# A change to a kernel

A Trainium2 kernel in raw Bass. Each change is traced through the code before it is run; then its result is given, and at the end why.

## The inputs

From the reference program:

~~~python
kernel_name = 'mk_cond_resid_d2_seqx_r4_b7c9f4'
_drawn_inputs = setup_inputs
def setup_inputs(seed: int=0):
    np.random.seed(seed)
    _w = jnp.asarray
    def _rec_inputs():
        import jax
        import jax.numpy as jnp
        _rk = jax.random.key(seed)
        x = -0.000125 + 0.9999 * jax.random.normal(jax.random.fold_in(_rk, 1), (32, 256, 256), jnp.float32)
        _lenS = 256 - jax.random.randint(jax.random.fold_in(_rk, 7), (32,), 0, max(1, 256 // 4) + 1, jnp.int32)
        _lenS2 = 256 - jax.random.randint(jax.random.fold_in(_rk, 8), (32,), 0, max(1, 256 // 4) + 1, jnp.int32)
        cond_1024 = 0.00782532 + 1.00527 * jax.random.normal(jax.random.fold_in(_rk, 11), (32, 256), jnp.float32)
        return (x, cond_1024)
    x, cond_1024 = _rec_inputs()
    def _L0_cond_setup():
        import jax, jax.numpy as jnp
        import numpy as np
        INV_SQRT2 = 0.7071067811865476
        key = jax.random.key(seed)
        k1, k2, k3, k4 = jax.random.split(key, 4)
        B, N, d = (8, 1024, 256)
        scale = 1.0 / np.sqrt(d)
        return {'v': jax.random.normal(k1, (B, N, d), dtype=jnp.float32), 'q_pool': jax.random.normal(k2, (B, d), dtype=jnp.float32), 'W1': jax.random.normal(k3, (d, d), dtype=jnp.float32) * scale, 'b1': jnp.zeros((d,), dtype=jnp.float32), 'W2': jax.random.normal(k4, (d, d), dtype=jnp.float32) * scale, 'b2': jnp.zeros((d,), dtype=jnp.float32)}
    _L0_cond_all = _L0_cond_setup()
    _L0_cond_in = {k: v for k, v in _L0_cond_all.items() if k in ('W1', 'b1', 'W2', 'b2')}
    del _L0_cond_all
    def _L1_cond_setup():
        import jax, jax.numpy as jnp
        import numpy as np
        N, T, D, H = (64, 128, 256, 256)
        key = jax.random.key(seed)
        k1, k2, k3, k4 = jax.random.split(key, 4)
        x = jax.random.normal(k1, (N, T, D), dtype=jnp.float32)
        h0 = jax.random.normal(k2, (N, H), dtype=jnp.float32)
        Wx = jax.random.normal(k3, (D, H), dtype=jnp.float32) / np.sqrt(D)
        Wh = jax.random.normal(k4, (H, H), dtype=jnp.float32) / np.sqrt(H)
        b = jnp.zeros((H,), dtype=jnp.float32)
        return {'x': x, 'h0': h0, 'Wx': Wx, 'Wh': Wh, 'b': b}
    _L1_cond_all = _L1_cond_setup()
    _L1_cond_in = {k: v for k, v in _L1_cond_all.items() if k in ('Wx', 'Wh', 'b')}
    del _L1_cond_all
    return {'x': x, 'cond_1024': cond_1024, 'L0_cond_W1': _L0_cond_in['W1'], 'L0_cond_b1': _L0_cond_in['b1'], 'L0_cond_W2': _L0_cond_in['W2'], 'L0_cond_b2': _L0_cond_in['b2'], 'L1_cond_Wx': _L1_cond_in['Wx'], 'L1_cond_Wh': _L1_cond_in['Wh'], 'L1_cond_b': _L1_cond_in['b']}
def setup_inputs(seed=0):
    import zlib
    import numpy as np
    out = dict(_drawn_inputs(seed))
    spreads = {'L0_cond_b1': (0.0, 0.8), 'L0_cond_b2': (0.0, 0.8), 'L1_cond_b': (0.0, 0.475)}
    factors = {}
    for name, (base, spread) in spreads.items():
        noise = np.random.default_rng([zlib.crc32(name.encode()), seed]).standard_normal(out[name].shape)
        drawn = base * np.exp(spread * noise) if base else spread * noise
        out[name] = jnp.asarray(drawn.astype(out[name].dtype))
    for name, factor in factors.items():
        out[name] = (out[name] * factor).astype(out[name].dtype)
    return out
~~~

## The kernel

This version passes the check below.

~~~python
from contextlib import ExitStack
import concourse.bass as bass
from concourse import mybir
F32 = mybir.dt.float32
BF16 = mybir.dt.bfloat16
F16 = mybir.dt.float16
ALU = mybir.AluOpType
ACT = mybir.ActivationFunctionType
P = 128
DMA = 16
F16_MAX = 65504.0
def build(nc, x, cond, w1, w2, wx, wh, b_cols, b_rows, out):
    D, T, B = x.shape
    HALVES = D // P
    CS = 16
    CHUNKS = T // CS
    N = CS * B
    PIECES = 8
    assert (B, D, T, HALVES) == (32, 256, 256, 2)
    x_view = x.rearrange("(k p) t b -> p k (t b)", p=P)
    out_view = out.rearrange("(k p) t b -> p k (t b)", p=P)
    with ExitStack() as ctx:
        def sb(name, shape, dt=F32):
            return ctx.enter_context(nc.sbuf_tensor(name, shape, dt))
        def sem(name):
            return ctx.enter_context(nc.semaphore(name))
        w1_t = sb("w1_t", [P, HALVES, D])
        w2_t = sb("w2_t", [P, HALVES, D])
        wx_sb = sb("wx_sb", [P, HALVES, D])
        wh_sb = sb("wh_sb", [P, HALVES, D])
        q_t = sb("q_t", [P, HALVES, B])
        bias = sb("bias", [P, 2 * HALVES])
        half_b2 = sb("half_b2", [P, HALVES])
        ones = sb("ones", [P, 512], BF16)
        wh_a = sb("wh_a", [P, HALVES, D], F16)
        wh_b = sb("wh_b", [P, HALVES, D], BF16)
        wh_c = sb("wh_c", [P, HALVES, D], BF16)
        wh_rest = sb("wh_rest", [P, HALVES, D])
        wh_last = sb("wh_last", [P, HALVES, D])
        BR = 65
        b_in = sb("b_in", [BR, D])
        b_hi = sb("b_hi", [BR, D], BF16)
        b_rest = sb("b_rest", [BR, D])
        b_mid = sb("b_mid", [BR, D], BF16)
        b_last = sb("b_last", [BR, D])
        b_split = sb("b_split", [P, D], BF16)
        z = sb("z", [P, HALVES, B])
        tanh_z = sb("tanh_z", [P, HALVES, B])
        silu2 = sb("silu2", [P, HALVES, B])
        g_t = sb("g_t", [P, HALVES, B])
        x1 = sb("x1", [P, HALVES, T * B])
        h_t = sb("h_t", [P, HALVES, T * B])
        h1 = sb("h1", [P, 2, HALVES, B], F16)
        h2 = sb("h2", [P, 2, HALVES, B], F16)
        pre = [[ctx.enter_context(nc.psum_tensor(f"pre_{s}{e}", [P, CS // 2, HALVES, B], F32)) for e in range(2)]
               for s in range(2)]
        z_ps = [ctx.enter_context(nc.psum_tensor(f"z_ps_{m}", [P, 512], F32)) for m in range(HALVES)]
        warm_ps = ctx.enter_context(nc.psum_tensor("warm_ps", [P, 512], F32))
        cond_loaded = sem("cond_loaded")
        bias_loaded = sem("bias_loaded")
        b_loaded = sem("b_loaded")
        w1_loaded = sem("w1_loaded")
        w2_loaded = sem("w2_loaded")
        wx_loaded = sem("wx_loaded")
        wh_loaded = sem("wh_loaded")
        x_loaded = [sem(f"x_loaded_{c}") for c in range(CHUNKS)]
        ones_ready = sem("ones_ready")
        half_b2_ready = sem("half_b2_ready")
        b_step = sem("b_step")
        b_split_ready = sem("b_split_ready")
        wh_a_ready = sem("wh_a_ready")
        wh_step = sem("wh_step")
        wh_split = sem("wh_split")
        z1_product = sem("z1_product")
        z2_product = sem("z2_product")
        z_ready = sem("z_ready")
        tanh_z1_ready = sem("tanh_z1_ready")
        tanh_z2_ready = sem("tanh_z2_ready")
        silu_ready = sem("silu_ready")
        g_ready = sem("g_ready")
        x1_ready = sem("x1_ready")
        pre_ready = sem("pre_ready")
        h1_ready = sem("h1_ready")
        h_ready = [sem(f"h_ready_{m}") for m in range(HALVES)]
        h2_ready = [sem(f"h2_ready_{m}") for m in range(HALVES)]
        out_ready = sem("out_ready")
        out_stored = sem("out_stored")
        STORES = [(c * CS, CS) for c in range(CHUNKS - 1)] + [(T - 16, 8), (T - 8, 4), (T - 4, 4)]
        block = ctx.enter_context(nc.Block())
        @block.sync
        def _(sp):
            sp.dma_start(w1_t[:], w1.rearrange("(k p) n -> p k n", p=P)).then_inc(w1_loaded, DMA)
            sp.dma_start(b_in[:], b_rows).then_inc(b_loaded, DMA)
            for c in range(CHUNKS):
                sp.dma_start(x1[:, :, c * N:(c + 1) * N], x_view[:, :, c * N:(c + 1) * N])\
                    .then_inc(x_loaded[c], DMA)
                if c == 0:
                    sp.dma_start(wx_sb[:], wx.rearrange("(k p) n -> p k n", p=P)).then_inc(wx_loaded, DMA)
            for first, steps in STORES:
                sp.wait_ge(out_ready, (first + steps) // 2)
                cols = slice(first * B, (first + steps) * B)
                sp.dma_start(out_view[:, :, cols], h_t[:, :, cols]).then_inc(out_stored, DMA)
            sp.wait_ge(out_stored, DMA * len(STORES))
        @block.gpsimd
        def _(pool):
            nc.gpsimd.memset(b_split[:], 0.0).then_inc(b_step, 1)
            pool.wait_ge(wh_a_ready, 1)
            nc.gpsimd.tensor_tensor(wh_rest[:], wh_sb[:], wh_a[:], ALU.subtract).then_inc(wh_step, 1)
            pool.wait_ge(wh_step, 1)
            nc.gpsimd.tensor_copy(wh_b[:], wh_rest[:]).then_inc(wh_step, 1)
            pool.wait_ge(wh_step, 2)
            nc.gpsimd.tensor_tensor(wh_last[:], wh_rest[:], wh_b[:], ALU.subtract).then_inc(wh_step, 1)
            pool.wait_ge(wh_step, 3)
            nc.gpsimd.tensor_copy(wh_c[:], wh_last[:]).then_inc(wh_split, 1)
        @block.scalar
        def _(act):
            act.dma_start(q_t[:], cond.rearrange("(k p) b -> p k b", p=P)).then_inc(cond_loaded, DMA)
            act.dma_start(bias[:], b_cols).then_inc(bias_loaded, DMA)
            act.dma_start(w2_t[:], w2.rearrange("(k p) n -> p k n", p=P)).then_inc(w2_loaded, DMA)
            act.dma_start(wh_sb[:], wh.rearrange("(k p) n -> p k n", p=P)).then_inc(wh_loaded, DMA)
            act.wait_ge(z_ready, HALVES)
            nc.scalar.activation(tanh_z[:], z[:], ACT.Tanh, scale=0.5).then_inc(tanh_z1_ready, 1)
            act.wait_ge(half_b2_ready, 1)
            for m in range(HALVES):
                act.wait_ge(z2_product, m + 1)
                done = nc.scalar.activation(tanh_z[:, m, :], z_ps[m][:, B:2 * B], ACT.Tanh,
                                            bias=half_b2[:, m:m + 1], scale=0.25)
            done.then_inc(tanh_z2_ready, 1)
            for t in range(T):
                s, slot, pos = t % CS, t // CS % 2, t % CS // 2
                z_t = pre[slot][s % 2][:, pos, :, :]
                act.wait_ge(pre_ready, t + 1)
                if t < T - 1:
                    nc.scalar.activation(h1[:, t % 2, :, :], z_t, ACT.Tanh).then_inc(h1_ready, 1)
                for m in range(HALVES):
                    nc.scalar.activation(h_t[:, m, t * B:(t + 1) * B], z_t[:, m, :], ACT.Tanh)\
                        .then_inc(h_ready[m], 1)
        @block.tensor
        def _(pe):
            def warm_up(n):
                for _ in range(n):
                    nc.tensor.matmul(warm_ps[:, 0:256], ones[:, 0:P], ones[:, 0:256], start=True, stop=True)
            def gate_layer(layer, w_t, operand, product):
                for m in range(HALVES):
                    for k in range(HALVES):
                        done = nc.tensor.matmul(z_ps[m][:, layer * B:(layer + 1) * B], w_t[:, k, m * P:(m + 1) * P],
                                                operand[:, k, :], start=(k == 0), stop=(k == HALVES - 1))
                    done.then_inc(product, 1)
            def lay_bias(c, e, m, opens=True):
                nc.tensor.matmul(pre[c % 2][e][:, :, m, :], b_split[:, m * P:(m + 1) * P], ones[:, 0:CS // 2 * B],
                                 start=(opens and m == 0), stop=False, skip_group_check=True)
            def lay_input(c, k, e, m, part):
                steps = slice(part * CS // 4, (part + 1) * CS // 4)
                moving = x1[:, k, c * N:(c + 1) * N].rearrange("p (s e b) -> p s e b", e=2, b=B)[:, steps, e, :]
                return nc.tensor.matmul(pre[c % 2][e][:, steps, m, :], wx_sb[:, k, m * P:(m + 1) * P], moving,
                                        start=False, stop=False, skip_group_check=True)
            def recur(t, k, m, weights, h_part, start=False, stop=False):
                s = t % CS
                return nc.tensor.matmul(pre[t // CS % 2][s % 2][:, s // 2, m, :], weights[:, k, m * P:(m + 1) * P],
                                        h_part, start=start, stop=stop, skip_group_check=True)
            pe.wait_ge(ones_ready, 1)
            warm_up(18)
            pe.wait_ge(cond_loaded, DMA)
            pe.wait_ge(w1_loaded, DMA)
            gate_layer(0, w1_t, q_t, z1_product)
            pe.wait_ge(wh_loaded, DMA)
            for k in range(HALVES):
                for m in range(HALVES):
                    recur(0, k, m, wh_sb, q_t[:, k, :], start=(k == m == 0))
            pe.wait_ge(silu_ready, 1)
            pe.wait_ge(w2_loaded, DMA)
            gate_layer(1, w2_t, silu2, z2_product)
            pe.wait_ge(b_split_ready, 1)
            lay_bias(0, 0, 0, opens=False)
            lay_bias(0, 0, 1)
            lay_bias(0, 1, 0)
            lay_bias(0, 1, 1)
            pe.wait_ge(wx_loaded, DMA)
            for k in range(HALVES):
                pe.wait_ge(x1_ready, k + 1)
                for m in range(HALVES):
                    done = lay_input(0, k, 0, m, 0)
            done.then_inc(pre_ready, 1)
            def fill_first(t):
                if t == 0:
                    for k in range(HALVES):
                        pe.wait_ge(x1_ready, HALVES + k + 1)
                        for m in range(HALVES):
                            lay_input(0, k, 1, m, 0)
                elif t <= 4:
                    k, e = (t - 1) // 2, (t - 1) % 2
                    pe.wait_ge(x1_ready, 4 + 2 * e + k + 1)
                    for m in range(HALVES):
                        lay_input(0, k, e, m, 1)
                elif t in (5, 6):
                    lay_bias(1, t - 5, 0)
                    lay_bias(1, t - 5, 1)
                elif t >= 8:
                    if t == 8:
                        pe.wait_ge(x1_ready, 2 * PIECES)
                    for n in (2 * (t - 8), 2 * (t - 8) + 1):
                        lay_input(1, n // 8, n // 4 % 2, n // 2 % 2, n % 2)
            def fill(t):
                c, s = t // CS, t % CS
                if c == 0:
                    fill_first(t)
                elif c < CHUNKS - 1:
                    if s == 0:
                        pe.wait_ge(x1_ready, PIECES * (c + 2))
                    if s in (0, 2, 4, 6):
                        lay_bias(c + 1, s // 4, s // 2 % 2)
                    if s >= 1:
                        lay_nth(c + 1, s - 1)
                    if s == CS - 1:
                        lay_nth(c + 1, s)
                else:
                    warm_up(2)
            def lay_nth(c, n):
                lay_input(c, n // 2 % 2, n // 8, n // 4 % 2, n % 2)
            for t in range(T):
                if t > 0:
                    h1_last, h2_last = h1[:, (t - 1) % 2, :, :], h2[:, (t - 1) % 2, :, :]
                    pe.wait_ge(h1_ready, t)
                    if t == 1:
                        pe.wait_ge(wh_split, 1)
                    for k in range(HALVES):
                        for m in range(HALVES):
                            for weights in (wh_a, wh_b, wh_c):
                                recur(t, k, m, weights, h1_last[:, k, :])
                    for k in range(HALVES):
                        pe.wait_ge(h2_ready[k], t)
                        for m in range(HALVES):
                            done = recur(t, k, m, wh_a, h2_last[:, k, :], stop=(k == HALVES - 1))
                    done.then_inc(pre_ready, 1)
                fill(t)
        @block.vector
        def _(dve):
            def scale_apart(k, e, part):
                steps = slice(part * CS // 4, (part + 1) * CS // 4)
                cols = x1[:, k, 0:N].rearrange("p (s e b) -> p s e b", e=2, b=B)[:, steps, e, :]
                nc.vector.tensor_tensor(cols, cols, g_t[:, k, :].unsqueeze(1).to_broadcast([P, CS // 4, B]), ALU.mult)\
                    .then_inc(x1_ready, 1)
            def scale(c, n):
                if n == 0:
                    dve.wait_ge(x_loaded[c], DMA)
                k, first = n // 4, c * N + n % 4 * P
                cols = x1[:, k, first:first + P].rearrange("p (s b) -> p s b", b=B)
                nc.vector.tensor_tensor(cols, cols, g_t[:, k, :].unsqueeze(1).to_broadcast([P, CS // 4, B]), ALU.mult)\
                    .then_inc(x1_ready, 1)
            def add_out(t):
                cols = slice(t * B, (t + 2) * B)
                nc.vector.tensor_tensor(h_t[:, :, cols], h_t[:, :, cols], x1[:, :, cols], ALU.add)\
                    .then_inc(out_ready, 1)
            nc.vector.memset(ones[:], 1.0).then_inc(ones_ready, 1)
            dve.wait_ge(bias_loaded, DMA)
            nc.vector.tensor_scalar(half_b2[:], bias[:, HALVES:2 * HALVES], 0.5, None, ALU.mult)\
                .then_inc(half_b2_ready, 1)
            dve.wait_ge(b_loaded, DMA)
            nc.vector.tensor_copy(b_hi[:], b_in[:]).then_inc(b_step, 1)
            dve.wait_ge(b_step, 2)
            nc.vector.tensor_tensor(b_rest[:], b_in[:], b_hi[:], ALU.subtract).then_inc(b_step, 1)
            dve.wait_ge(b_step, 3)
            nc.vector.tensor_copy(b_mid[:], b_rest[:]).then_inc(b_step, 1)
            dve.wait_ge(b_step, 4)
            nc.vector.tensor_tensor(b_last[:], b_rest[:], b_mid[:], ALU.subtract).then_inc(b_step, 1)
            nc.vector.tensor_copy(b_split[0:1, :], b_hi[0:1, :]).then_inc(b_split_ready, 1)
            nc.vector.tensor_copy(b_split[32:33, :], b_mid[32:33, :]).then_inc(b_split_ready, 1)
            dve.wait_ge(b_step, 5)
            nc.vector.tensor_copy(b_split[64:65, :], b_last[64:65, :]).then_inc(b_split_ready, 1)
            for m in range(HALVES):
                dve.wait_ge(z1_product, m + 1)
                nc.vector.tensor_scalar(z[:, m, :], z_ps[m][:, 0:B], bias[:, m:m + 1], None, ALU.add)\
                    .then_inc(z_ready, 1)
            dve.wait_ge(tanh_z1_ready, 1)
            nc.vector.scalar_tensor_tensor(out=silu2[:], in0=tanh_z[:], scalar=1.0, in1=z[:],
                                           op0=ALU.add, op1=ALU.mult).then_inc(silu_ready, 1)
            dve.wait_ge(wh_loaded, DMA)
            nc.vector.tensor_scalar(wh_a[:], wh_sb[:], F16_MAX, -F16_MAX, ALU.min, ALU.max).then_inc(wh_a_ready, 1)
            dve.wait_ge(tanh_z2_ready, 1)
            nc.vector.tensor_scalar(g_t[:], tanh_z[:], 0.5, 2.5, ALU.mult, ALU.add).then_inc(g_ready, 1)
            dve.wait_ge(g_ready, 1)
            dve.wait_ge(x_loaded[0], DMA)
            for part in range(2):
                for e in range(2):
                    for k in range(HALVES):
                        scale_apart(k, e, part)
            for t in range(T):
                c, s = t // CS, t % CS
                for m in range(HALVES if t < T - 1 else 0):
                    dve.wait_ge(h_ready[m], t + 1)
                    nc.vector.tensor_tensor(h2[:, t % 2, m, :], h_t[:, m, t * B:(t + 1) * B], h1[:, t % 2, m, :],
                                            ALU.subtract).then_inc(h2_ready[m], 1)
                if c == 0:
                    if s < PIECES:
                        scale(1, s)
                    else:
                        scale(2, s - PIECES)
                elif s % 2 == 1 and c + 2 < CHUNKS:
                    scale(c + 2, s // 2)
                if t % 2 == 0 and t >= 2:
                    add_out(t - 2)
            for m in range(HALVES):
                dve.wait_ge(h_ready[m], T)
            add_out(T - 2)
def kernel(**inputs):
    import numpy as np
    import concourse.bacc as bacc
    from concourse.bass_utils import run_bass_kernel_spmd
    b1, b2, b = (np.asarray(inputs[n]) for n in ("L0_cond_b1", "L0_cond_b2", "L1_cond_b"))
    b_rows = np.zeros((65, b.size), b.dtype)
    b_rows[0::32] = b
    laid = {
        "x": np.transpose(inputs["x"], (2, 1, 0)),
        "cond": np.transpose(inputs["cond_1024"]),
        "w1": np.transpose(inputs["L0_cond_W1"]),
        "w2": np.transpose(inputs["L0_cond_W2"]),
        "wx": inputs["L1_cond_Wx"],
        "wh": inputs["L1_cond_Wh"],
        "b_cols": np.concatenate([b1.reshape(-1, P), b2.reshape(-1, P)]).T,
        "b_rows": b_rows,
    }
    nc = bacc.Bacc("TRN2", target_bir_lowering=False, num_devices=1)
    arrays, args = {}, []
    for name, a in laid.items():
        a = np.ascontiguousarray(a)
        arrays[f"in_{name}"] = a
        args.append(nc.dram_tensor(f"in_{name}", a.shape, mybir.dt.from_np(a.dtype), kind="ExternalInput").ap())
    args.append(nc.dram_tensor("out_dram", laid["x"].shape, F32, kind="ExternalOutput").ap())
    build(nc, *args)
    r = run_bass_kernel_spmd(nc, [arrays], core_ids=[0])
    return np.ascontiguousarray(np.transpose(r.results[0]["out_dram"], (2, 1, 0)))
~~~

## The check

Each version is built for the chip and then run in the instruction-level simulator with its race detector on. The run must end, and the outputs must be finite and agree with the reference within bounds. A version can fail by a data race, a semaphore race, a deadlock, NaN or inf, wrong values, a read of memory that it has not written, or a refusal by the build. The simulator fills memory that was never written with NaN and refuses most reads of bytes that still belong to an earlier tile. The race detector takes semaphore waits and drains, with what follows from them, as order. Queue order serves between TensorE's matmuls and transposes, except in the row-tile case below; on another engine it does not order a compute instruction's write after an earlier compute instruction's read, whatever the distance. It also counts as data races, when nothing orders them, two engines on one PSUM bank and 32-partition quadrant, reads included; two matmuls from different row tiles of one tiling mode into one bank and quadrant; and two Pool instructions in which different Q7 cores both read or both write the same 16 partitions, the cores being counted from each operand's start partition. A wait on an engine's compute instruction covers its earlier compute instructions. Most reads of SBUF or PSUM bytes last written under another tensor's name are refused, padding included.

## Change 1, to the kernel above

~~~diff
--- before.py
+++ after.py
@@ -9,16 +9,13 @@
 P = 128
 DMA = 16
 F16_MAX = 65504.0
-def build(nc, x, cond, w1, w2, wx, wh, b_cols, b_rows, out):
-    D, T, B = x.shape
-    HALVES = D // P
-    CS = 16
-    CHUNKS = T // CS
-    N = CS * B
+def build(nc, x, cond, w1, w2, wx, wh, b_gate, b_rows, out):
+    CHUNKS, HALVES, N = x.shape[1:]
+    D, B = HALVES * P, cond.shape[2]
+    CS = N // B
+    T = CHUNKS * CS
     PIECES = 8
-    assert (B, D, T, HALVES) == (32, 256, 256, 2)
-    x_view = x.rearrange("(k p) t b -> p k (t b)", p=P)
-    out_view = out.rearrange("(k p) t b -> p k (t b)", p=P)
+    assert (B, D, T, CS) == (32, 256, 256, 16)
     with ExitStack() as ctx:
         def sb(name, shape, dt=F32):
             return ctx.enter_context(nc.sbuf_tensor(name, shape, dt))
@@ -29,8 +26,8 @@
         wx_sb = sb("wx_sb", [P, HALVES, D])
         wh_sb = sb("wh_sb", [P, HALVES, D])
         q_t = sb("q_t", [P, HALVES, B])
-        bias = sb("bias", [P, 2 * HALVES])
-        half_b2 = sb("half_b2", [P, HALVES])
+        gate_b = sb("gate_b", [1, 2, D])
+        factors = sb("factors", [1, 2, B])
         ones = sb("ones", [P, 512], BF16)
         wh_a = sb("wh_a", [P, HALVES, D], F16)
         wh_b = sb("wh_b", [P, HALVES, D], BF16)
@@ -44,36 +41,36 @@
         b_mid = sb("b_mid", [BR, D], BF16)
         b_last = sb("b_last", [BR, D])
         b_split = sb("b_split", [P, D], BF16)
-        z = sb("z", [P, HALVES, B])
         tanh_z = sb("tanh_z", [P, HALVES, B])
         silu2 = sb("silu2", [P, HALVES, B])
         g_t = sb("g_t", [P, HALVES, B])
-        x1 = sb("x1", [P, HALVES, T * B])
-        h_t = sb("h_t", [P, HALVES, T * B])
+        x1 = sb("x1", [P, CHUNKS, HALVES, N])
+        h_t = sb("h_t", [P, CHUNKS, HALVES, N])
         h1 = sb("h1", [P, 2, HALVES, B], F16)
         h2 = sb("h2", [P, 2, HALVES, B], F16)
         pre = [[ctx.enter_context(nc.psum_tensor(f"pre_{s}{e}", [P, CS // 2, HALVES, B], F32)) for e in range(2)]
                for s in range(2)]
-        z_ps = [ctx.enter_context(nc.psum_tensor(f"z_ps_{m}", [P, 512], F32)) for m in range(HALVES)]
+        z_ps = [ctx.enter_context(nc.psum_tensor(f"z_ps_{layer}", [P, 512], F32))[:, 0:HALVES * B]
+                .rearrange("p (m b) -> p m b", b=B) for layer in range(2)]
         warm_ps = ctx.enter_context(nc.psum_tensor("warm_ps", [P, 512], F32))
         cond_loaded = sem("cond_loaded")
-        bias_loaded = sem("bias_loaded")
+        gate_b_loaded = sem("gate_b_loaded")
         b_loaded = sem("b_loaded")
         w1_loaded = sem("w1_loaded")
         w2_loaded = sem("w2_loaded")
         wx_loaded = sem("wx_loaded")
         wh_loaded = sem("wh_loaded")
+        x_first_loaded = sem("x_first_loaded")
         x_loaded = [sem(f"x_loaded_{c}") for c in range(CHUNKS)]
         ones_ready = sem("ones_ready")
-        half_b2_ready = sem("half_b2_ready")
+        factors_ready = sem("factors_ready")
         b_step = sem("b_step")
         b_split_ready = sem("b_split_ready")
-        wh_a_ready = sem("wh_a_ready")
+        wh_b_ready = sem("wh_b_ready")
         wh_step = sem("wh_step")
         wh_split = sem("wh_split")
         z1_product = sem("z1_product")
         z2_product = sem("z2_product")
-        z_ready = sem("z_ready")
         tanh_z1_ready = sem("tanh_z1_ready")
         tanh_z2_ready = sem("tanh_z2_ready")
         silu_ready = sem("silu_ready")
@@ -85,47 +82,54 @@
         h2_ready = [sem(f"h2_ready_{m}") for m in range(HALVES)]
         out_ready = sem("out_ready")
         out_stored = sem("out_stored")
-        STORES = [(c * CS, CS) for c in range(CHUNKS - 1)] + [(T - 16, 8), (T - 8, 4), (T - 4, 4)]
+        STORES = [(c, 0, CS) for c in range(CHUNKS - 1)] + [(CHUNKS - 1, 0, 8), (CHUNKS - 1, 8, 4), (CHUNKS - 1, 12, 4)]
+        FIRST = N // 2
         block = ctx.enter_context(nc.Block())
         @block.sync
         def _(sp):
-            sp.dma_start(w1_t[:], w1.rearrange("(k p) n -> p k n", p=P)).then_inc(w1_loaded, DMA)
-            sp.dma_start(b_in[:], b_rows).then_inc(b_loaded, DMA)
-            for c in range(CHUNKS):
-                sp.dma_start(x1[:, :, c * N:(c + 1) * N], x_view[:, :, c * N:(c + 1) * N])\
-                    .then_inc(x_loaded[c], DMA)
-                if c == 0:
-                    sp.dma_start(wx_sb[:], wx.rearrange("(k p) n -> p k n", p=P)).then_inc(wx_loaded, DMA)
-            for first, steps in STORES:
-                sp.wait_ge(out_ready, (first + steps) // 2)
+            sp.dma_start(w1_t[:], w1).then_inc(w1_loaded, DMA)
+            sp.dma_start(w2_t[:], w2).then_inc(w2_loaded, DMA)
+            sp.dma_start(wx_sb[:], wx).then_inc(wx_loaded, DMA)
+            sp.dma_start(x1[:, 0, :, 0:FIRST], x[:, 0, :, 0:FIRST]).then_inc(x_first_loaded, DMA)
+            sp.dma_start(x1[:, 0, :, FIRST:N], x[:, 0, :, FIRST:N]).then_inc(x_loaded[0], DMA)
+            sp.wait_ge(wh_loaded, DMA)
+            sp.wait_ge(x_first_loaded, DMA)
+            for c in range(1, CHUNKS):
+                sp.dma_start(x1[:, c, :, :], x[:, c, :, :]).then_inc(x_loaded[c], DMA)
+            for c, first, steps in STORES:
+                sp.wait_ge(out_ready, (c * CS + first + steps) // 2)
                 cols = slice(first * B, (first + steps) * B)
-                sp.dma_start(out_view[:, :, cols], h_t[:, :, cols]).then_inc(out_stored, DMA)
+                sp.dma_start(out[:, c, :, cols], h_t[:, c, :, cols]).then_inc(out_stored, DMA)
             sp.wait_ge(out_stored, DMA * len(STORES))
         @block.gpsimd
         def _(pool):
             nc.gpsimd.memset(b_split[:], 0.0).then_inc(b_step, 1)
-            pool.wait_ge(wh_a_ready, 1)
-            nc.gpsimd.tensor_tensor(wh_rest[:], wh_sb[:], wh_a[:], ALU.subtract).then_inc(wh_step, 1)
-            pool.wait_ge(wh_step, 1)
-            nc.gpsimd.tensor_copy(wh_b[:], wh_rest[:]).then_inc(wh_step, 1)
-            pool.wait_ge(wh_step, 2)
+            pool.wait_ge(b_loaded, DMA)
+            nc.gpsimd.tensor_copy(b_hi[:], b_in[:]).then_inc(b_step, 1)
+            pool.wait_ge(b_step, 2)
+            nc.gpsimd.tensor_tensor(b_rest[:], b_in[:], b_hi[:], ALU.subtract).then_inc(b_step, 1)
+            nc.gpsimd.tensor_copy(b_split[0:1, :], b_hi[0:1, :]).then_inc(b_split_ready, 1)
+            pool.wait_ge(b_step, 3)
+            nc.gpsimd.tensor_copy(b_mid[:], b_rest[:]).then_inc(b_step, 1)
+            pool.wait_ge(b_step, 4)
+            nc.gpsimd.tensor_tensor(b_last[:], b_rest[:], b_mid[:], ALU.subtract).then_inc(b_step, 1)
+            nc.gpsimd.tensor_copy(b_split[32:33, :], b_mid[32:33, :]).then_inc(b_split_ready, 1)
+            pool.wait_ge(b_step, 5)
+            nc.gpsimd.tensor_copy(b_split[64:65, :], b_last[64:65, :]).then_inc(b_split_ready, 1)
+            pool.wait_ge(wh_b_ready, 1)
             nc.gpsimd.tensor_tensor(wh_last[:], wh_rest[:], wh_b[:], ALU.subtract).then_inc(wh_step, 1)
             pool.wait_ge(wh_step, 3)
             nc.gpsimd.tensor_copy(wh_c[:], wh_last[:]).then_inc(wh_split, 1)
         @block.scalar
         def _(act):
-            act.dma_start(q_t[:], cond.rearrange("(k p) b -> p k b", p=P)).then_inc(cond_loaded, DMA)
-            act.dma_start(bias[:], b_cols).then_inc(bias_loaded, DMA)
-            act.dma_start(w2_t[:], w2.rearrange("(k p) n -> p k n", p=P)).then_inc(w2_loaded, DMA)
-            act.dma_start(wh_sb[:], wh.rearrange("(k p) n -> p k n", p=P)).then_inc(wh_loaded, DMA)
-            act.wait_ge(z_ready, HALVES)
-            nc.scalar.activation(tanh_z[:], z[:], ACT.Tanh, scale=0.5).then_inc(tanh_z1_ready, 1)
-            act.wait_ge(half_b2_ready, 1)
-            for m in range(HALVES):
-                act.wait_ge(z2_product, m + 1)
-                done = nc.scalar.activation(tanh_z[:, m, :], z_ps[m][:, B:2 * B], ACT.Tanh,
-                                            bias=half_b2[:, m:m + 1], scale=0.25)
-            done.then_inc(tanh_z2_ready, 1)
+            act.dma_start(q_t[:], cond).then_inc(cond_loaded, DMA)
+            act.dma_start(gate_b[:], b_gate).then_inc(gate_b_loaded, DMA)
+            act.dma_start(wh_sb[:], wh).then_inc(wh_loaded, DMA)
+            act.dma_start(b_in[:], b_rows).then_inc(b_loaded, DMA)
+            act.wait_ge(z1_product, 1)
+            nc.scalar.activation(tanh_z[:], z_ps[0], ACT.Tanh, scale=0.5).then_inc(tanh_z1_ready, 1)
+            act.wait_ge(z2_product, 1)
+            nc.scalar.activation(tanh_z[:], z_ps[1], ACT.Tanh, scale=0.25).then_inc(tanh_z2_ready, 1)
             for t in range(T):
                 s, slot, pos = t % CS, t // CS % 2, t % CS // 2
                 z_t = pre[slot][s % 2][:, pos, :, :]
@@ -133,25 +137,29 @@
                 if t < T - 1:
                     nc.scalar.activation(h1[:, t % 2, :, :], z_t, ACT.Tanh).then_inc(h1_ready, 1)
                 for m in range(HALVES):
-                    nc.scalar.activation(h_t[:, m, t * B:(t + 1) * B], z_t[:, m, :], ACT.Tanh)\
+                    nc.scalar.activation(h_t[:, t // CS, m, s * B:(s + 1) * B], z_t[:, m, :], ACT.Tanh)\
                         .then_inc(h_ready[m], 1)
         @block.tensor
         def _(pe):
             def warm_up(n):
                 for _ in range(n):
                     nc.tensor.matmul(warm_ps[:, 0:256], ones[:, 0:P], ones[:, 0:256], start=True, stop=True)
+            def gate_bias(layer):
+                for m in range(HALVES):
+                    nc.tensor.matmul(z_ps[layer][:, m, :], gate_b[:, layer, m * P:(m + 1) * P], factors[:, layer, :],
+                                     start=(m == 0), stop=False, skip_group_check=True)
             def gate_layer(layer, w_t, operand, product):
-                for m in range(HALVES):
-                    for k in range(HALVES):
-                        done = nc.tensor.matmul(z_ps[m][:, layer * B:(layer + 1) * B], w_t[:, k, m * P:(m + 1) * P],
-                                                operand[:, k, :], start=(k == 0), stop=(k == HALVES - 1))
-                    done.then_inc(product, 1)
+                for k in range(HALVES):
+                    for m in range(HALVES):
+                        done = nc.tensor.matmul(z_ps[layer][:, m, :], w_t[:, k, m * P:(m + 1) * P], operand[:, k, :],
+                                                start=False, stop=(k == HALVES - 1), skip_group_check=True)
+                done.then_inc(product, 1)
             def lay_bias(c, e, m, opens=True):
                 nc.tensor.matmul(pre[c % 2][e][:, :, m, :], b_split[:, m * P:(m + 1) * P], ones[:, 0:CS // 2 * B],
                                  start=(opens and m == 0), stop=False, skip_group_check=True)
             def lay_input(c, k, e, m, part):
                 steps = slice(part * CS // 4, (part + 1) * CS // 4)
-                moving = x1[:, k, c * N:(c + 1) * N].rearrange("p (s e b) -> p s e b", e=2, b=B)[:, steps, e, :]
+                moving = x1[:, c, k, :].rearrange("p (s e b) -> p s e b", e=2, b=B)[:, steps, e, :]
                 return nc.tensor.matmul(pre[c % 2][e][:, steps, m, :], wx_sb[:, k, m * P:(m + 1) * P], moving,
                                         start=False, stop=False, skip_group_check=True)
             def recur(t, k, m, weights, h_part, start=False, stop=False):
@@ -159,18 +167,22 @@
                 return nc.tensor.matmul(pre[t // CS % 2][s % 2][:, s // 2, m, :], weights[:, k, m * P:(m + 1) * P],
                                         h_part, start=start, stop=stop, skip_group_check=True)
             pe.wait_ge(ones_ready, 1)
-            warm_up(18)
+            warm_up(14)
+            pe.wait_ge(factors_ready, 2)
+            pe.wait_ge(gate_b_loaded, DMA)
+            gate_bias(0)
             pe.wait_ge(cond_loaded, DMA)
             pe.wait_ge(w1_loaded, DMA)
             gate_layer(0, w1_t, q_t, z1_product)
+            gate_bias(1)
             pe.wait_ge(wh_loaded, DMA)
             for k in range(HALVES):
                 for m in range(HALVES):
                     recur(0, k, m, wh_sb, q_t[:, k, :], start=(k == m == 0))
+            pe.wait_ge(w2_loaded, DMA)
             pe.wait_ge(silu_ready, 1)
-            pe.wait_ge(w2_loaded, DMA)
             gate_layer(1, w2_t, silu2, z2_product)
-            pe.wait_ge(b_split_ready, 1)
+            pe.wait_ge(b_split_ready, 3)
             lay_bias(0, 0, 0, opens=False)
             lay_bias(0, 0, 1)
             lay_bias(0, 1, 0)
@@ -237,50 +249,37 @@
         def _(dve):
             def scale_apart(k, e, part):
                 steps = slice(part * CS // 4, (part + 1) * CS // 4)
-                cols = x1[:, k, 0:N].rearrange("p (s e b) -> p s e b", e=2, b=B)[:, steps, e, :]
+                cols = x1[:, 0, k, :].rearrange("p (s e b) -> p s e b", e=2, b=B)[:, steps, e, :]
                 nc.vector.tensor_tensor(cols, cols, g_t[:, k, :].unsqueeze(1).to_broadcast([P, CS // 4, B]), ALU.mult)\
                     .then_inc(x1_ready, 1)
             def scale(c, n):
                 if n == 0:
                     dve.wait_ge(x_loaded[c], DMA)
-                k, first = n // 4, c * N + n % 4 * P
-                cols = x1[:, k, first:first + P].rearrange("p (s b) -> p s b", b=B)
+                k, first = n // 4, n % 4 * P
+                cols = x1[:, c, k, first:first + P].rearrange("p (s b) -> p s b", b=B)
                 nc.vector.tensor_tensor(cols, cols, g_t[:, k, :].unsqueeze(1).to_broadcast([P, CS // 4, B]), ALU.mult)\
                     .then_inc(x1_ready, 1)
             def add_out(t):
-                cols = slice(t * B, (t + 2) * B)
-                nc.vector.tensor_tensor(h_t[:, :, cols], h_t[:, :, cols], x1[:, :, cols], ALU.add)\
+                c, cols = t // CS, slice(t % CS * B, (t % CS + 2) * B)
+                nc.vector.tensor_tensor(h_t[:, c, :, cols], h_t[:, c, :, cols], x1[:, c, :, cols], ALU.add)\
                     .then_inc(out_ready, 1)
             nc.vector.memset(ones[:], 1.0).then_inc(ones_ready, 1)
-            dve.wait_ge(bias_loaded, DMA)
-            nc.vector.tensor_scalar(half_b2[:], bias[:, HALVES:2 * HALVES], 0.5, None, ALU.mult)\
-                .then_inc(half_b2_ready, 1)
-            dve.wait_ge(b_loaded, DMA)
-            nc.vector.tensor_copy(b_hi[:], b_in[:]).then_inc(b_step, 1)
-            dve.wait_ge(b_step, 2)
-            nc.vector.tensor_tensor(b_rest[:], b_in[:], b_hi[:], ALU.subtract).then_inc(b_step, 1)
-            dve.wait_ge(b_step, 3)
-            nc.vector.tensor_copy(b_mid[:], b_rest[:]).then_inc(b_step, 1)
-            dve.wait_ge(b_step, 4)
-            nc.vector.tensor_tensor(b_last[:], b_rest[:], b_mid[:], ALU.subtract).then_inc(b_step, 1)
-            nc.vector.tensor_copy(b_split[0:1, :], b_hi[0:1, :]).then_inc(b_split_ready, 1)
-            nc.vector.tensor_copy(b_split[32:33, :], b_mid[32:33, :]).then_inc(b_split_ready, 1)
-            dve.wait_ge(b_step, 5)
-            nc.vector.tensor_copy(b_split[64:65, :], b_last[64:65, :]).then_inc(b_split_ready, 1)
-            for m in range(HALVES):
-                dve.wait_ge(z1_product, m + 1)
-                nc.vector.tensor_scalar(z[:, m, :], z_ps[m][:, 0:B], bias[:, m:m + 1], None, ALU.add)\
-                    .then_inc(z_ready, 1)
+            nc.vector.memset(factors[:, 0, :], 1.0).then_inc(factors_ready, 1)
+            nc.vector.memset(factors[:, 1, :], 2.0).then_inc(factors_ready, 1)
             dve.wait_ge(tanh_z1_ready, 1)
-            nc.vector.scalar_tensor_tensor(out=silu2[:], in0=tanh_z[:], scalar=1.0, in1=z[:],
+            nc.vector.scalar_tensor_tensor(out=silu2[:], in0=tanh_z[:], scalar=1.0, in1=z_ps[0],
                                            op0=ALU.add, op1=ALU.mult).then_inc(silu_ready, 1)
             dve.wait_ge(wh_loaded, DMA)
-            nc.vector.tensor_scalar(wh_a[:], wh_sb[:], F16_MAX, -F16_MAX, ALU.min, ALU.max).then_inc(wh_a_ready, 1)
+            nc.vector.tensor_scalar(wh_a[:], wh_sb[:], F16_MAX, -F16_MAX, ALU.min, ALU.max).then_inc(wh_step, 1)
+            dve.wait_ge(wh_step, 1)
+            nc.vector.tensor_tensor(wh_rest[:], wh_sb[:], wh_a[:], ALU.subtract).then_inc(wh_step, 1)
+            dve.wait_ge(wh_step, 2)
+            nc.vector.tensor_copy(wh_b[:], wh_rest[:]).then_inc(wh_b_ready, 1)
             dve.wait_ge(tanh_z2_ready, 1)
             nc.vector.tensor_scalar(g_t[:], tanh_z[:], 0.5, 2.5, ALU.mult, ALU.add).then_inc(g_ready, 1)
             dve.wait_ge(g_ready, 1)
-            dve.wait_ge(x_loaded[0], DMA)
             for part in range(2):
+                dve.wait_ge(x_loaded[0] if part else x_first_loaded, DMA)
                 for e in range(2):
                     for k in range(HALVES):
                         scale_apart(k, e, part)
@@ -288,7 +287,7 @@
                 c, s = t // CS, t % CS
                 for m in range(HALVES if t < T - 1 else 0):
                     dve.wait_ge(h_ready[m], t + 1)
-                    nc.vector.tensor_tensor(h2[:, t % 2, m, :], h_t[:, m, t * B:(t + 1) * B], h1[:, t % 2, m, :],
+                    nc.vector.tensor_tensor(h2[:, t % 2, m, :], h_t[:, c, m, s * B:(s + 1) * B], h1[:, t % 2, m, :],
                                             ALU.subtract).then_inc(h2_ready[m], 1)
                 if c == 0:
                     if s < PIECES:
@@ -306,17 +305,21 @@
     import numpy as np
     import concourse.bacc as bacc
     from concourse.bass_utils import run_bass_kernel_spmd
-    b1, b2, b = (np.asarray(inputs[n]) for n in ("L0_cond_b1", "L0_cond_b2", "L1_cond_b"))
+    def halves_apart(a):
+        return np.asarray(a).reshape(2, P, -1).transpose(1, 0, 2)
+    b = np.asarray(inputs["L1_cond_b"])
     b_rows = np.zeros((65, b.size), b.dtype)
     b_rows[0::32] = b
+    steps, features = inputs["x"].shape[1:]
+    x = np.transpose(inputs["x"], (2, 1, 0)).reshape(2, P, steps // 16, -1)
     laid = {
-        "x": np.transpose(inputs["x"], (2, 1, 0)),
-        "cond": np.transpose(inputs["cond_1024"]),
-        "w1": np.transpose(inputs["L0_cond_W1"]),
-        "w2": np.transpose(inputs["L0_cond_W2"]),
-        "wx": inputs["L1_cond_Wx"],
-        "wh": inputs["L1_cond_Wh"],
-        "b_cols": np.concatenate([b1.reshape(-1, P), b2.reshape(-1, P)]).T,
+        "x": x.transpose(1, 2, 0, 3),
+        "cond": halves_apart(np.transpose(inputs["cond_1024"])),
+        "w1": halves_apart(np.transpose(inputs["L0_cond_W1"])),
+        "w2": halves_apart(np.transpose(inputs["L0_cond_W2"])),
+        "wx": halves_apart(inputs["L1_cond_Wx"]),
+        "wh": halves_apart(inputs["L1_cond_Wh"]),
+        "b_gate": np.stack([inputs["L0_cond_b1"], inputs["L0_cond_b2"]])[None],
         "b_rows": b_rows,
     }
     nc = bacc.Bacc("TRN2", target_bir_lowering=False, num_devices=1)
@@ -328,4 +331,5 @@
     args.append(nc.dram_tensor("out_dram", laid["x"].shape, F32, kind="ExternalOutput").ap())
     build(nc, *args)
     r = run_bass_kernel_spmd(nc, [arrays], core_ids=[0])
-    return np.ascontiguousarray(np.transpose(r.results[0]["out_dram"], (2, 1, 0)))
+    made = r.results[0]["out_dram"].transpose(2, 0, 1, 3).reshape(features, steps, -1)
+    return np.ascontiguousarray(np.transpose(made, (2, 1, 0)))
~~~

### Trace

1. Hunks in order.
- Header: `x` arrives as [128, 16, 2, 512]; CHUNKS=16, HALVES=2, N=512, B=32, CS=16.
- Buffers: `bias`, `half_b2`, `z` go; `gate_b` [1,2,256] and `factors` [1,2,32] come; `x1`, `h_t` become [P,16,2,512].
- `z_ps` is now one bank per layer, viewed [P,2,32].
- Semaphores: new `gate_b_loaded`, `x_first_loaded`, `factors_ready`, `wh_b_ready`; `bias_loaded`, `z_ready`, `half_b2_ready`, `wh_a_ready` go.
- SP: loads reordered, chunk 0 split at FIRST=256, STORES reindexed.
- Pool: takes the `b_*` chain, keeps `wh_last`, `wh_c`.
- ACT: loads `b_in`; both gate tanh read PSUM.
- PE: `gate_bias`, `gate_layer` with `start=False`, `b_split_ready` wait 1 to 3.
- DVE: `factors` memsets, `silu2` reads `z_ps[0]`, makes `wh_a`, `wh_rest`, `wh_b`.
- Host: new layouts.

2. Layout. `x` transposed is (D,T,B); reshape (2,128,16,512), transpose(1,2,0,3) gives [p,c,k,(s b)]. The output transpose(2,0,1,3) gives [k,p,c,n], reshaped (256,256,32): the inverse. `halves_apart` gives [p,k,n], equal to the old rearrange. Stores: c=0 waits `out_ready` 8; (15,0,8) waits 124; (15,12,4) waits 128. DVE issues 127 `add_out` in the loop plus one, 128 in all. `add_out(14)` takes chunk 0, columns 448:512; `add_out(254)` chunk 15, the same columns. Indices agree.

3. Chunk 0 split. `scale_apart` part 0 takes s 0:4 of "(s e b)", columns 0:256, behind `x_first_loaded`; part 1 takes 256:512 behind `x_loaded[0]`. Each DMA has its own semaphore. SP's waits on `wh_loaded` and `x_first_loaded` depend only on DMAs issued without waits, so no cycle forms.

4. Gate accumulation. `gate_bias(0)` m=0 has `start=True`: bits of the bank clear on all four quadrants, columns 0:32 are written. m=1, without start, overwrites columns 32:64, where bits are clear. The Trainium skill, PSUM — Partial Sum Buffer, gives this idiom: one first flag per bank and quadrant, groups on disjoint columns. `gate_layer` then adds. Layer 1 repeats this in its own bank; `recur(0,...)` starts in `pre[0][0]`, another bank. Banks: 4+2+1=7 of 8. Values: tanh(0.5·z1) as before; 0.25·(W2·silu2 + 2·b2) = 0.25·W2·silu2 + 0.5·b2, the old `half_b2` form.

5. Does the one-row bias matmul conflict across row tiles? Both operands are fp32, K=1, starting at partition 0, M=128. The `gate_bias` matmuls share row position 0 with each other, and so do the K=128 matmuls. The rule concerns different row tiles of one tiling mode; no such pair exists, so TensorE queue order serves. `factors_ready` 2 is both memsets, and `gate_b_loaded` precedes the read.

6. PSUM readers. ACT reads `z_ps[0]` after `z1_product` 1, raised on the last matmul; MATMULs complete in program order. DVE reads `z_ps[0]` after `tanh_z1_ready`, so after ACT. One PSUM tensor input only (`in1`), which is legal. After `z1_product`, PE writes only other banks. ACT rewrites `tanh_z` after `z2_product`, which follows PE's `silu_ready` wait, which follows DVE's read. `g_t` follows `tanh_z2_ready`. Ordered throughout.

7. `wh` chain. `wh_step`: DVE raises 1 (`wh_a`) and 2 (`wh_rest`); Pool raises 3 only after `pool.wait_ge(wh_b_ready, 1)`, which follows DVE's wait for 2. Each wait has one possible set of increments. `wh_split` follows `wh_step` 3, hence `wh_a`, `wh_b`, `wh_c` are all complete before PE's t=1 reads.

8. Pool chain, semaphores. `b_step`: memset 1, `b_hi` 2, `b_rest` 3, `b_mid` 4, `b_last` 5. The memset and the `b_hi` copy have no wait between them, but write different tensors with start partition 0, so each core keeps its own partitions; `wait_ge(b_step, 2)` needs both increments. Every read-after-write in the chain has its wait. `b_split_ready` 3 needs all three copies, closing PE's read of `b_split`.

9. Pool chain, cores. The check counts cores from each operand's start partition and flags two unordered Pool instructions in which different cores both read or both write the same 16 partitions. The Trainium skill, GPSIMD Engine Reference, warns that consecutive Pool instructions are no barrier between cores. Neighbour pairs with no wait between:
- `tensor_tensor(b_rest[:], b_in[:], b_hi[:])` and `tensor_copy(b_split[0:1, :], b_hi[0:1, :])`: all operands start at 0; partitions 0–15 belong to core 0 in both. No conflict.
- `tensor_tensor(b_last[:], b_rest[:], b_mid[:], ...)` and `tensor_copy(b_split[32:33, :], b_mid[32:33, :])`: in the first, `b_mid` starts at 0, so partitions 32–47 are read by core 2. In the second, `b_mid[32:33]` starts at 32, so partition 32 is read by core 0. Both read `b_mid` row 32, and write in that partition group (`b_last`, `b_split`).

Is there an order? `pool.wait_ge(b_step, 4)` stands before the subtract and covers only the `b_mid` copy and earlier. `pool.wait_ge(b_step, 5)` comes after the copy. Nothing lies between the two. Reads count under this rule, so the pair is a race on every schedule. In the passing version this pair ran on DVE, where the core rule does not apply.

10. Remaining Pool pairs. The `b_split[64:65]` copy follows `b_step` 5, so it is ordered after `b_last`. It is unordered with the `[32:33]` copy, but the partitions differ and core 0 serves both. The `[64:65]` copy is then followed by `wh_last` with only `wh_b_ready` between, a DVE semaphore that does not follow the copy. There core 0 touches partition 64 while core 4 touches 64–79, on different tensors; the `[32:33]` copy stands likewise against `wh_last`. These are further candidates, met later. The `[0:1]` copy against the `b_mid` copy keeps core 0 on both sides.

11. Legality and removed waits. Pool operands are all SBUF, starting at 0, 32 or 64; no PSUM access. The removed `bias_loaded`, `half_b2_ready` and `z_ready` waits guarded buffers that no longer exist; `b_loaded` moved to Pool with its reader. `ones_ready` still precedes `lay_bias`. SBUF use barely changes: `gate_b` adds 2 KiB.

12. Weighing. Layout, accumulation, values and semaphore counts hold, and no wait cycle appears. The fault that is certain is step 9: cores 2 and 0 both read `b_mid` partition 32 in adjacent Pool instructions with no wait between. It comes early, before the recurrence. The forecast is a data race reported at `tensor_copy(b_split[32:33, :], b_mid[32:33, :])`.

Verdict before the run: it fails with a data race (chance of passing: 10 in 100).

### Result

The version failed with a data race.

~~~text
RaceCondition: Serialization hazard (Pool instruction with Q7 core 2 reading SBUF partitions 32-47 then Pool instruction with Q7 core 0 reading SBUF partitions 32-47): the earlier instruction is Pool instruction #11 and engine Pool is only synchronized with Pool instructions through #10 when the current instruction issues; two Q7 cores both reading, or both writing, the same 16 SBUF partitions at the same time can corrupt data and hang the Pool engine (seen on trn2 hardware). Make the Pool engine wait for the earlier instruction's completion before it issues the current one.
Earlier instruction:
I-122 :  PL TensorTensor wait:S[b_step]>=4 out=[dt.float32@b_last_set:[[256, 65], [1, 256]]] in=[dt.float32@b_rest_set:[[256, 65], [1, 256]], dt.bfloat16@b_mid_set:[[256, 65], [1, 256]]] op=AluOpType.subtract  update:S[b_step]++1
Current instruction:
I-123 :  PL TensorCopy out=[dt.bfloat16@b_split_set+8192:[[256, 1], [1, 256]]] in=[dt.bfloat16@b_mid_set+8192:[[256, 1], [1, 256]]]  update:S[b_split_ready]++1
~~~

## Trying a fix

Step 9 found this. The message's Pool #11 is the `b_last` subtract, whose core 2 reads `b_mid` partitions 32-47; the current copy reads row 32 on core 0, with Pool synchronized only through #10. Moving it behind `pool.wait_ge(b_step, 5)` orders it. Step 10's pairs with `wh_last` need a wait for all three `b_split` copies.

~~~diff
--- before.py
+++ after.py
@@ -114,7 +114,8 @@
             pool.wait_ge(b_step, 4)
             nc.gpsimd.tensor_tensor(b_last[:], b_rest[:], b_mid[:], ALU.subtract).then_inc(b_step, 1)
+            pool.wait_ge(b_step, 5)
             nc.gpsimd.tensor_copy(b_split[32:33, :], b_mid[32:33, :]).then_inc(b_split_ready, 1)
-            pool.wait_ge(b_step, 5)
             nc.gpsimd.tensor_copy(b_split[64:65, :], b_last[64:65, :]).then_inc(b_split_ready, 1)
+            pool.wait_ge(b_split_ready, 3)
             pool.wait_ge(wh_b_ready, 1)
             nc.gpsimd.tensor_tensor(wh_last[:], wh_rest[:], wh_b[:], ALU.subtract).then_inc(wh_step, 1)
~~~

The wait for `b_step` 5 covers every earlier Pool instruction, so both late copies start after the subtract. Between themselves they use core 0 on different partition groups. The wait for `b_split_ready` 3 counts exactly Pool's three earlier increments, so it closes the pairs with `wh_last` without a cycle or an ambiguous count. The remaining risk is a fault in the gate matmuls or the new layout that the early stop hid; their indices and orders check out. Chance of passing: 90 in 100.

The patched version passed the check.

The run confirms that the two edits together pass; neither was tested alone, and the patched version was not run on a chip. The patch cures the fault with completion waits. It gives up the overlap of the `b_split[32:33, :]` copy with the `b_last` subtract, and of the copies with `wh_last`, and keeps the chain on Pool. The second edit mends the candidates of step 10, which the failing run never reported.

## Why change 1 failed

The deciding rule comes from the check and the message: two Q7 cores may not both read, or both write, the same 16 partitions unordered, and a core's number follows from the operand's start partition. Before the change these lines ran on VectorE, which has no Q7 cores; no wait stood between the subtract and the copy there either.

The message says such overlap can corrupt data and hang Pool, seen on trn2 hardware.

The trace in hindsight. One remark is inexact: step 8 says that no wait stands between the memset and the `b_hi` copy, but `pool.wait_ge(b_loaded, DMA)` does. It waits on a DMA and does not order the memset, so the step's conclusion stands. Step 9 decided the case: it also named the place of the `b_step` 5 wait, which the message does not. The message reports the read side; step 9's remark on writes was not reported. The pairs of step 10 are closed in the patched version by `pool.wait_ge(b_split_ready, 3)`; whether they would fail alone was not run.

To carry over. When a chain moves from VectorE to Pool, count the Q7 core of each operand from its start partition, and check that a completion wait orders any two Pool instructions, adjacent or not, in which different cores both read or both write the same 16 partitions. Here these were the slices starting at partition 32 or 64 and the instructions that cover those partitions from partition 0.
